# A change to a kernel

A Trainium2 kernel in raw Bass. Each change is traced through the code before it is run; then its result is given, and at the end why.

## The inputs

From the reference program:

~~~python
kernel_name = 'mk_conv_seq_d2_conv_nchw192_r2_9e36c9'
~~~

The reference program's inputs, by name, type and shape:

~~~text
x: float32 [8, 96, 64, 64]
L0_conv_plk_filter: float32 [96, 1, 17, 17]
L0_conv_bn1_gamma: float32 [96]
L0_conv_bn1_beta: float32 [96]
L0_conv_bn1_mean: float32 [96]
L0_conv_bn1_var: float32 [96]
L0_conv_pw_weight: float32 [96, 96]
L0_conv_bn2_gamma: float32 [96]
L0_conv_bn2_beta: float32 [96]
L0_conv_bn2_mean: float32 [96]
L0_conv_bn2_var: float32 [96]
L0_conv_se_w1: float32 [32, 96]
L0_conv_se_b1: float32 [32]
L0_conv_se_w2: float32 [96, 32]
L0_conv_se_b2: float32 [96]
L0_conv_gamma: float32 [1]
L1_conv_ln_g: float32 [96]
L1_conv_ln_b: float32 [96]
L1_conv_W_in: float32 [96, 384]
L1_conv_conv_w: float32 [192, 4]
L1_conv_conv_b: float32 [192]
L1_conv_W_xproj: float32 [192, 38]
L1_conv_W_dt: float32 [6, 192]
L1_conv_b_dt: float32 [192]
L1_conv_A_log: float32 [192, 16]
L1_conv_D: float32 [192]
L1_conv_W_out: float32 [192, 96]
~~~

## The kernel

This version passes the check below. Parts that the changes do not touch are left out, as marked.

~~~python
from contextlib import ExitStack
from functools import partial
import concourse.bass as bass
from concourse import mybir
F32 = mybir.dt.float32
BF16 = mybir.dt.bfloat16
ALU = mybir.AluOpType
ACT = mybir.ActivationFunctionType
AX_X = mybir.AxisListType.X
P = 128
B, C, H, W = 8, 96, 64, 64
L = H * W
BN_EPS = 1e-5
LN_EPS = 1e-5
K = 17
PAD = K // 2
XH = W // 2
SHIFTS = PAD + 1
CB = 4
BATCHES = C // CB
FCOLS = SHIFTS * 2
FROWS = 2 * K
CY, CX = 16, 4
ROWS = CY + 2 * PAD
CELLS = 2 * PAD // CX + 1
CELL = CELLS * CX
NCY = H // CY
NEAR = CELLS // 2
XC = W // CX
XP = XC + 2 * NEAR
YG = 4
NYG = CY // YG
DI = 192
HALF = DI // 2
DS = 16
DR = 6
DCONV = 4
T = 1024
SL = 512
NS = L // SL
CHUNKS = L // T
HALO = DCONV - 1
XN = T + 2 * HALO
GC = P // DS
UNITS = DI // GC
HU = UNITS // 2
QN = 32 // GC
ITERS = B * CHUNKS
EXP_LN = 6
LEAD = 8
POOL_UNITS = (2, 6, 10, 14, 18, 22)
def upper(ap):
    return ap.bitcast(BF16)[:, 1::2]
def upper3(ap):
    return ap.bitcast(BF16)[:, :, 1::2]
def wait(eng, sem, count, when=True):
    if when is True or not isinstance(when, (bool, int)) or when:
        eng.wait_ge(sem, count)
def over_slices(eng, *stages):
    most = max(lead for lead, _ in stages)
    def image(b, last=False):
        for s in range(NS):
            for lead, what in stages:
                if s + lead < NS:
                    what(b, s + lead)
                elif not last:
                    what(b + 1, s + lead - NS)
# ... lines 68 to 75 left out
def over_first(eng, *stages):
    most = max(lead for lead, _ in stages)
    for s in range(-most, NS):
        for lead, what in stages:
            if 0 <= s + lead < NS:
                what(0, s + lead)
def over_last(eng, *stages):
    most = max(lead for lead, _ in stages)
    for s in range(-most, NS):
        for lead, what in stages:
            if 0 <= s + lead < NS:
                what(s + lead)
def after(eng, sem, count):
    if not isinstance(count, int) or count > 0:
        eng.wait_ge(sem, count)
def load_exp_ln(nc):
    nc.scalar.add_instruction(mybir.InstLoadActFuncSet(name=nc.get_next_instruction_name(), act_func_set_id=EXP_LN, ins=[], outs=[]))
def convolution(nc, d, hs):
    with ExitStack() as ctx:
        def sb(name, shape, dt=F32):
            return ctx.enter_context(nc.sbuf_tensor(name, shape, dt))
        def sem(name):
            return ctx.enter_context(nc.semaphore(name))
# ... lines 99 to 114 left out
        pw = [ctx.enter_context(nc.psum_tensor(f"pw{i}", [P, SL], F32)) for i in range(2)]
        pc = [ctx.enter_context(nc.psum_tensor(f"pc{i}", [P, SL], F32)) for i in range(CB)]
# ... lines 117 to 133 left out
        NCONST = 3 + 3 + 4
        X_DMAS = 2 + 2 * 3
# ... lines 136 to 147 left out
                    def put(p, q, a, lo, n):
                        sp.dma_start(xraw[buf][p:p + n, q, :], rows[a, lo:lo + n, cols]).then_inc(x_in[buf], 16)
# ... lines 150 to 179 left out
                def take(s, buf):
                    nc.gpsimd.tensor_copy(part[buf][:, :, :], upper3(wide[:, :, bass.ds(s * (CB * CELL), CB * CELL)])).then_inc(part_ready, 1)
# ... lines 182 to 192 left out
                def evacuate_weights(s, buf, yg, batches_before):
                    bank = yg % 2
                    if batches_before is not None:
                        act.wait_ge(conv_done[buf], CB * batches_before)
                    act.wait_ge(w_ready, NYG * s + yg + 1)
                    src = pw[bank][:, 0:YG * CB * CELL].rearrange("p (y n o) -> p y n o", y=YG, o=CX)
                    to = toep[buf][:, :, yg * YG * CX:(yg + 1) * YG * CX].rearrange("p n (y o) -> p y n o", o=CX)
                    nc.scalar.copy(to, src).then_inc(w_evac[bank], 1)
# ... lines 201 to 253 left out
                def batch_norm(s, buf, loads):
                    dve.wait_ge(x_in[buf], 16 * X_DMAS * loads)
                    for c in range(CB):
                        at = s * CB + c
                        for h in range(2):
                            rows = slice(64 * h, 64 * h + 64)
                            src = xraw[buf][:, :, :].rearrange("p q (c b x) -> p q c b x", c=CB, b=B)
                            for k, cells in enumerate((slice(0, 1), slice(1, NCY - 1), slice(NCY - 1, NCY))):
                                last = nc.vector.tensor_scalar(xpad[buf][rows, c, cells, :, NEAR:NEAR + XC], src[:, cells, c, :, h::2],
                                                               scale[0:2 * ROWS, k, bass.ds(at, 1)], shift[0:2 * ROWS, k, bass.ds(at, 1)], ALU.mult, ALU.add)
                    last.then_inc(x_ready, 1)
# ... lines 265 to 273 left out
                def weights(s, buf, yg):
                    bank = yg % 2
                    if yg == 0:
                        pe.wait_ge(part_ready, s + 1)
                    pe.wait_ge(w_evac[bank], (NYG // 2) * s + yg // 2)
                    for r in range(YG):
                        for h in range(2):
                            last = nc.tensor.matmul(pw[bank][64 * h:64 * h + 64, r * CB * CELL:(r + 1) * CB * CELL],
                                                    bands[:, yg * YG + r, :, :].rearrange("p a y -> p (a y)"),
                                                    part[buf][:, h, :],
                                                    start=True, stop=True, skip_group_check=True)
                    last.then_inc(w_ready, 1)
# ... lines 286 to 305 left out
def tap_rows():
    pieces = []
    for tap in range(DCONV):
        lo = 0
        while lo < C:
            j, at = divmod(tap * C + lo, P)
            hi = min(C, lo + P - at)
            pieces.append((tap, lo, hi, j, at))
            lo = hi
    return pieces
def channel_rows():
    return [(0, 0, 0, 0, HALF), (0, HALF, 1, 0, P - HALF), (1, 0, 1, P - HALF, HALF), (1, 64, 1, P - HALF, HALF)]
# ... lines 318 to 329 left out
        for tap, lo, hi, j, at in tap_rows():
# ... lines 331 to 333 left out
        for col, at, h, lo, hi in channel_rows():
# ... lines 335 to 351 left out
def pointwise(nc, d, hs, gate, w):
    with ExitStack() as ctx:
        def sb(name, shape, dt=F32):
            return ctx.enter_context(nc.sbuf_tensor(name, shape, dt))
        def sem(name):
            return ctx.enter_context(nc.semaphore(name))
        HID = 32
        GROUPS = B * XH // 4
        GPB = GROUPS // B
# ... lines 361 to 380 left out
        pt = [ctx.enter_context(nc.psum_tensor(f"pt{i}", [P, SL], F32)) for i in range(2)]
        pp = [ctx.enter_context(nc.psum_tensor(f"pp{i}", [P, SL], F32)) for i in range(2)]
        ps = [ctx.enter_context(nc.psum_tensor(f"ps{i}", [P, SL], F32)) for i in range(2)]
# ... lines 384 to 402 left out
            def _(sp):
                for dst, src in loads:
                    sp.dma_start(dst, src).then_inc(p_in, 16)
                for b in range(B):
                    sp.wait_ge(gelu_done, GPB * (b + 1))
                    sp.dma_start(d["act_scr"][b], act_out[b % 2][:, :, :].rearrange("c y x -> c (y x)")).then_inc(g_out[b % 2], 16)
                for i in range(2):
                    sp.wait_ge(g_out[i], 16 * (B // 2))
            @block.gpsimd
            def _(pool):
                for dst, src in mixer.loads:
                    pool.dma_start(dst, src).then_inc(w_loaded, 16)
# ... lines 415 to 417 left out
                def mix(g):
                    pe.wait_ge(t_evac, g + 1)
                    if g >= 2:
                        pe.wait_ge(gelu_done, g - 1)
                    nc.tensor.matmul(pp[g % 2][0:C, :], wpw[:, :], ht[g % 2][:, :], start=True, stop=True).then_inc(mixed, 1)
# ... lines 423 to 507 left out
def normalise(nc, d, gate, w):
    RING = 8
    NX = 4
    with ExitStack() as ctx:
        def sb(name, shape, dt=F32):
            return ctx.enter_context(nc.sbuf_tensor(name, shape, dt))
        def sem(name):
            return ctx.enter_context(nc.semaphore(name))
# ... lines 516 to 528 left out
        px = [ctx.enter_context(nc.psum_tensor(f"px{i}", [P, SL], F32)) for i in range(NX)]
        pv = [ctx.enter_context(nc.psum_tensor(f"pv{i}", [P, SL], F32)) for i in range(NX)]
# ... lines 531 to 537 left out
        centred = sem("centred")
# ... lines 539 to 545 left out
        with nc.Block() as block:
# ... lines 547 to 552 left out
                def load(b, s):
                    r = s % RING
                    after(sp, added, NS * b + s - RING + 1)
                    sp.dma_start(h_in[:, r, :], d["act_scr"][b, :, s * SL:(s + 1) * SL]).then_inc(loaded[r], 16)
                    sp.dma_start(x_in[:, r, :], d["x_tok"][b, :, s * SL:(s + 1) * SL]).then_inc(loaded[r], 16)
# ... lines 558 to 570 left out
                def add(b, s):
                    r = s % RING
                    dve.wait_ge(loaded[r], 32 * (NS // RING * b + s // RING + 1))
                    after(dve, centred, NS * b + s - RING + 1)
                    nc.vector.scalar_tensor_tensor(x1[:, r, :], h_in[:, r, :], gate[:, bass.ds(b, 1)], x_in[:, r, :],
                                                   ALU.mult, ALU.add).then_inc(added, 1)
                def scale(b, s):
                    r = s % RING
                    dve.wait_ge(rs_ready, NS * b + s + 1)
                    after(dve, affine, NS * b + s - RING + 1)
                    nc.vector.scalar_tensor_tensor(xs[:, r, :], px[s % NX][0:C, :], lng[:, 0:1], rs[:, r, :],
                                                   ALU.mult, ALU.mult).then_inc(scaled, 1)
                def shift(b, s):
                    r = s % RING
                    dve.wait_ge(scaled, NS * b + s + 1)
                    after(dve, stored[r], 16 * (NS // RING * b + s // RING))
                    nc.vector.tensor_scalar(xo[:, r, :], xs[:, r, :], lng[:, 1:2], None, ALU.add).then_inc(affine, 1)
                over_first(dve, (5, add), (1, scale), (0, shift))
            @block.tensor
            def _(pe):
                pe.wait_ge(centrer_made, 1)
                def centre(b, s):
                    pe.wait_ge(added, NS * b + s + 1)
                    after(pe, scaled, NS * b + s - NX + 1)
                    nc.tensor.matmul(px[s % NX][0:C, :], centrer[:, :], x1[:, s % RING, :], start=True, stop=True).then_inc(centred, 1)
                def variance(b, s):
                    pe.wait_ge(squared, NS * b + s + 1)
                    after(pe, ln_ready, NS * b + s - NX + 1)
                    nc.tensor.matmul(pv[s % NX][0:C, :], averager[:, :], sq[:, s % RING, :], start=True, stop=True).then_inc(var_ready, 1)
                over_first(pe, (3, centre), (1, variance))
            @block.scalar
            def _(act):
                act.wait_ge(ln_set, 1)
                def square(b, s):
                    act.wait_ge(centred, NS * b + s + 1)
                    after(act, var_ready, NS * b + s - RING + 1)
                    nc.scalar.activation(sq[:, s % RING, :], px[s % NX][0:C, :], ACT.Square).then_inc(squared, 1)
                def invert(b, s):
                    r = s % RING
                    act.wait_ge(var_ready, NS * b + s + 1)
                    after(act, rs_ready, NS * b + s - RING + 1)
                    nc.scalar.activation(ln[:, r, :], pv[s % NX][0:C, :], ACT.Ln, bias=eps[:, 0:1]).then_inc(ln_ready, 1)
                    after(act, scaled, NS * b + s - RING + 1)
                    act.wait_ge(ln_ready, NS * b + s + 1)
                    nc.scalar.activation(rs[:, r, :], ln[:, r, :], ACT.Exp, scale=-0.5).then_inc(rs_ready, 1)
                def store(b, s):
                    act.wait_ge(affine, NS * b + s + 1)
                    act.dma_start(xn[b, :, HALO + s * SL:HALO + (s + 1) * SL], xo[:, s % RING, :]).then_inc(stored[s % RING], 16)
                over_first(act, (4, square), (2, invert), (0, store))
def scan(nc, d, w, gate_all):
    with ExitStack() as ctx:
        def sb(name, shape, dt=F32):
            return ctx.enter_context(nc.sbuf_tensor(name, shape, dt))
        def sem(name):
            return ctx.enter_context(nc.semaphore(name))
        def pair(name, make=None):
            return [(make or sem)(f"{name}{i}") for i in range(2)]
        DRIVE_LAG, SCAN_LAG, C_LAG = 1, 2, 3
        BY_POOL = POOL_UNITS
        POOL_QUADS = tuple(sorted({n % 8 // 2 for n in BY_POOL}))
        POOL_LEAD = 2
        NDA, NSLOT, NHR, NHC = 4, 3, 4, 6
        NBLK = SL // P
# ... lines 634 to 663 left out
        ntok = sb("ntok", [P, NBLK, C])
        squares = sb("squares", [P, NBLK, C])
        nout = sb("nout", [C, SL])
        u_ps = [ctx.enter_context(nc.psum_tensor(f"u_ps{i}", [P, 2 * SL], F32)) for i in range(NSLOT)]
        y_ps = ctx.enter_context(nc.psum_tensor("y_ps", [P, SL], F32))
        prep_ps = ctx.enter_context(nc.psum_tensor("prep_ps", [P, SL], F32))
# ... lines 670 to 683 left out
        prep_out = sem("prep_out")
# ... lines 685 to 702 left out
        y_sum = sem("y_sum")
        gated = sem("gated")
        projected = sem("projected")
        res_ready = sem("res_ready")
# ... lines 707 to 709 left out
        centred = sem("centred_first")
        tokens_out = sem("tokens_out")
        norm_step = sem("norm_step")
        tokens_scaled = sem("tokens_scaled")
        turned_back = sem("turned_back_first")
        norm_out = sem("norm_out")
        norm_stored = sem("norm_stored_first")
        CARRY_AT = 10
        SKIP_AT = 3
        NPREP = 10
        PART = (slice(0, SL), slice(SL, T), slice(T, T + SL))
        HALVES = (slice(0, T), slice(T, T + SL))
        SILU_AT = 0
        LOW_AT = 1
        DT_AT = (3, 4, 5)
        CONV_AT = ((13, 14, 14), (15, 16, 16), (17, 18, 18))
        SUM_AT = (7, 8, 9)
        U_AT = (10, 12)
        BSPLIT_AT = 5
        XN_AT = 0
        FIRST_LOAD_AT = 13
        BC_AT, B_RAW_AT, B_SPLIT_STORE_AT, STACK_AT = 4, 5, 7, 8
        B_AT = (11, 13)
        C_AT = (14, 16, 18, 20)
        DT_STORE_AT = (10, 12)
        U_STORE_AT = (12, 14)
        TAP_ROWS = tap_rows()
        NG = UNITS // 8
        SLICE_AT, Z_AT = 15, (21, 22)
        SUM_Y_AT, PROJECT_AT, RES_AT, OUT_STORE_AT = (0, 10), 11, 12, 13
        NORM_IN_AT, NORM_GATE_AT, CENTRE_AT, TOKENS_AT, SQUARE_AT, SCALE_AT = 5, 10, 12, 13, 14, 15
        TURN_AT, NORM_OUT_AT, NORM_STORE_AT = 20, 21, 22
        NORM_PASSES = 2 * (ITERS - CHUNKS)
        CHANNELS = (slice(0, SL), slice(SL, SL + SL // 2))
        SLICE_DMAS = 7
        Y_STORE_AT = tuple(8 * (g + 1) + 1 if g < NG - 1 else UNITS for g in range(NG))
        NPD = len(BY_POOL)
        NDD = UNITS - NPD
        def by_dve(n):
            return sum(1 for m in range(n) if m not in BY_POOL)
        def by_pool(n):
            return n - by_dve(n)
        def drives(n, pn):
            return NDD * pn + by_dve(n + 1)
        def pool_drives(n, pn):
            return NPD * pn + by_pool(n + 1)
        def group(n):
            return n // 8, n % 8 // 2, n % 2
        def place(n, dr):
            g = NG * dr + n // 8
            return g % 2, g // 2 + 1
        def earlier(lag, u, n, it, dr):
            if isinstance(u, int) and u < lag:
                return None
            if n >= lag:
                return u - lag, n - lag, it, dr
            return u - lag, n - lag + UNITS, it - (1 - dr), 1 - dr
        def later(lead, u, n, it, dr):
            if n + lead < UNITS:
                return u + lead, n + lead, it, dr
            return u + lead, n + lead - UNITS, it + dr, 1 - dr
        OUT_LAG = 2 * CHUNKS
        def slice_of(it):
            return it // CHUNKS - 1, (it + 1) % CHUNKS * T
        def norm_slice(it, dr):
            return it // CHUNKS + 1, it * 3 % CHUNKS * T + dr * SL
        def run(eng, *tasks):
            def ahead(kind, pn):
                for m in range(UNITS):
                    for has, what in tasks:
                        if has == kind:
                            what(m, pn, 0, pn, (False, False))
# ... lines 782 to 819 left out
        with nc.Block() as block:
            @block.sync
            def _(sp):
                def ready(*counts):
                    return [c if isinstance(c, int) else sp.snap(sp.to_reg(c)) for c in counts]
                def tokens(it, dr):
                    return it % CHUNKS * T if dr == 0 else it % CHUNKS * -T + (CHUNKS - 1) * T
                def rows_by_four(scr, g):
                    return scr[g, :, :, :].rearrange("c b t -> c (b t)").unsqueeze(1).broadcast_to([32, 4, 2 * T])
                def load_dt(u, n, it, dr):
                    pn = 2 * it + dr
                    stored, free = ready(16 * 4 * (pn + 1), u - 8)
                    if n == 0:
                        sp.wait_ge(dt_stored[0], stored)
                    if n == 16:
                        sp.wait_ge(dt_stored[1], stored)
                    wait(sp, decay_ready, free, not isinstance(u, int) or u >= 16)
                    r, _ = place(n, dr)
                    sp.dma_start(dt_rep[r][:, :, :].rearrange("p b t -> p (b t)"), rows_by_four(d["dt_scr"][dr], n // 8)).then_inc(dt_in[r], 16)
# ... lines 839 to 852 left out
                def front(u, n, it, dr):
                    if isinstance(u, int) and u == 0:
                        sp.wait_ge(u_in[0], 16)
                    if n % 8 == 3:
                        load_dt(*later(5, u, n, it, dr))
                    if n % 8 == 5:
                        load_u(*later(3, u, n, it, dr))
                def conv(m, pn, it, dr, beside):
                    if m == XN_AT:
                        counts = (16 * (pn - 1) if beside[1] else 16 * (NORM_PASSES + 1), NPREP * (pn - 1) + 3)
                        stored, done = ready(*counts)
                        it = it if isinstance(it, int) else it % ITERS
                        wait(sp, prep_done, done, not isinstance(pn, int) or pn > 0)
                        wait(sp, norm_stored, stored, not isinstance(pn, int) or pn > 1)
                        for tap, lo, hi, j, at in TAP_ROWS:
                            first = tokens(it, dr) + (tap if dr == 0 else 2 * HALO - tap)
                            sp.dma_start(xn[at:at + hi - lo, j, :], d["xn_scr"][it // CHUNKS, lo:hi, bass.ds(first, T)]).then_inc(xn_in, 16)
                def prep(m, pn, it, dr, beside):
                    first = isinstance(pn, int) and pn == 0
                    bc = d["bc_scr"][dr]
# ... lines 873 to 905 left out
                    for h in range(2):
                        if m == DT_STORE_AT[h]:
                            made, free = ready(NPREP * pn + 9 + h, UNITS * (pn - 1))
                            sp.wait_ge(prep_out, made)
                            wait(sp, decay_ready, free, not first)
                            for j in range(4):
# ... lines 912 to 929 left out
                def back(m, p, it, dr):
                    if m in Y_STORE_AT:
                        g = Y_STORE_AT.index(m)
                        made, = ready(NG * p + g + 1)
                        sp.wait_ge(y_ready, made)
                        for b in range(2):
                            for i in range(2):
                                at = 32 * (2 * b + i)
                                row = 32 * (2 * g + b)
                                sp.dma_start(d["y_scr"][dr][it // CHUNKS, row:row + 32, bass.ds(tokens(it, dr) + i * SL, SL)],
                                             y_sb[at:at + 32, :]).then_inc(y_stored, 16)
                def gate(m, k, it, dr, norming):
                    if m == SLICE_AT:
                        image, at = slice_of(it)
# ... lines 944 to 950 left out
                        for to, scr in ((y_fwd, d["y_scr"][0]), (y_bwd, d["y_scr"][1])):
                            sp.dma_start(to[:, 0:SL], scr[image, 0:P, bass.ds(at, SL)]).then_inc(slice_in, 16)
                            for s in range(2):
                                sp.dma_start(to[64 * s:64 * s + 64, SL:], scr[image, P:DI, bass.ds(at + s * (SL // 2), SL // 2)]).then_inc(slice_in, 16)
                def slice_out(m, k, it, dr, norming):
                    if m == OUT_STORE_AT:
                        image, at = slice_of(it)
                        made, = ready(k + 1)
                        sp.wait_ge(res_ready, made)
                        sp.dma_start(d["out"][image, :, bass.ds(at + dr * SL, SL)], res[:, :]).then_inc(out_stored, 16)
                def norm(m, p, it, dr, slicing):
                    if m == NORM_IN_AT:
                        image, at = norm_slice(it, dr)
                        free, = ready(p + 1)
                        sp.wait_ge(centred, free)
                        sp.dma_start(gate_now[:, :], gate_all[:, bass.ds(image, 1)]).then_inc(norm_in, 16)
                        sp.dma_start(nh[:, :], d["act_scr"][image, :, bass.ds(at, SL)]).then_inc(norm_in, 16)
                        sp.dma_start(nx[:, :], d["x_tok"][image, :, bass.ds(at, SL)]).then_inc(norm_in, 16)
                    if m == NORM_STORE_AT:
                        image, at = norm_slice(it, dr)
                        made, = ready(p + 1)
                        sp.wait_ge(norm_out, made)
                        sp.dma_start(d["xn_scr"][image, :, bass.ds(at + HALO, SL)], nout[:, :]).then_inc(norm_stored, 16)
                run(sp, ("front", front), ("prep", prep), ("conv", conv), ("back", back), ("gate", gate), ("norm", norm), ("slice", slice_out))
                LAST = 2 * ITERS
                sp.wait_ge(norm_in, 48 * NORM_PASSES)
                sp.wait_ge(norm_stored, 16 * (NORM_PASSES + 1))
                sp.wait_ge(y_stored, 16 * 4 * NG * LAST)
                sp.wait_ge(slice_in, 16 * SLICE_DMAS * (LAST - OUT_LAG + 1))
                sp.wait_ge(out_stored, 16 * (LAST - OUT_LAG))
                sp.wait_ge(xn_in, 96 * (LAST + 2))
                sp.wait_ge(b_raw_in, 16 * (LAST + 1))
# ... lines 983 to 996 left out
            def _(pe):
                def front(u, n, it, dr):
# ... lines 999 to 1007 left out
                    for i in range(2):
                        sl = slice(i * SL, (i + 1) * SL)
                        mm = nc.tensor.matmul(u_ps[nv % NSLOT][:, sl], w["spread"][:, q, :], upper(stack_b[drv][:, sl]), start=True, stop=True)
                    mm.then_inc(b_spread, 1)
                def back(m, p, it, dr):
                    if m == UNITS:
# ... lines 1014 to 1030 left out
                                at = 32 * (2 * b + i)
                                if g < 2:
                                    rows, cols, steps = slice(0, P), slice(64 * g + 32 * b, 64 * g + 32 * b + 32), PART[i]
                                else:
                                    rows, cols, steps = slice(64 * i, 64 * i + 64), slice(P + 32 * b, P + 32 * b + 32), PART[2]
                                nc.tensor.matmul(y_ps[at:at + 32, :], w["skip"][rows, cols], xa[dr][rows, steps], start=False, stop=False)
                def conv(m, pn, it, dr, beside):
                    for g, j in ((g, j) for g in range(3) for j in range(3) if CONV_AT[g][j] == m):
                        if j == 0:
                            if g == 0:
                                pe.wait_ge(xn_in, 96 * (pn + 1))
                            wait(pe, prep_out, NPREP * pn + g, not isinstance(pn, int) or pn + g > 0)
                            if g == 0 and beside[1]:
                                pe.wait_ge(tokens_out, pn - 1)
                            elif g == 0 and beside[0]:
                                pe.wait_ge(res_ready, pn - 1 - OUT_LAG)
                        if g < 2:
                            mm = nc.tensor.matmul(prep_ps[:, :], w["conv"][:, j, 0:P], xn[:, j, PART[g]], start=(j == 0), stop=(j == 2))
                        else:
                            for s in range(2):
                                mm = nc.tensor.matmul(prep_ps[64 * s:64 * s + 64, :], w["conv"][:, j, P:DI], xn[:, j, PART[s]],
                                                      start=(j == 0), stop=(j == 2))
                        if j == 2:
                            mm.then_inc(prep_done, 1)
                def prep(m, pn, it, dr, beside):
                    if m == LOW_AT:
                        pe.wait_ge(silu_done, pn + 1)
                        pe.wait_ge(prep_out, NPREP * pn + 3)
                        if beside[0]:
                            pe.wait_ge(gated, 2 * (pn - 1 - OUT_LAG) + 1)
                        for s in range(2):
                            nc.tensor.matmul(prep_ps[64 * s:64 * s + 64, :], w["low"][:, 0, :], xa[dr][:, PART[s]], start=True, stop=False)
                        for s in range(2):
                            rows = slice(64 * s, 64 * s + 64)
                            mm = nc.tensor.matmul(prep_ps[rows, :], w["low"][rows, 1, :], xa[dr][rows, PART[2]], start=False, stop=True)
                        mm.then_inc(prep_done, 1)
                    if m in DT_AT:
                        g = DT_AT.index(m)
                        pe.wait_ge(prep_out, NPREP * pn + 4 + g)
                        if g < 2:
                            rows = slice(64 * g, 64 * g + DR)
                            mm = nc.tensor.matmul(prep_ps[:, :], w["dt"][rows, 0:P], low[rows, :], start=True, stop=True)
                        else:
                            for s in range(2):
                                rows = slice(64 * s, 64 * s + DR)
                                mm = nc.tensor.matmul(prep_ps[64 * s:64 * s + 64, :], w["dt"][rows, P:DI], low[rows, :], start=True, stop=True)
                        mm.then_inc(prep_done, 1)
                    if m in SUM_AT:
                        g = SUM_AT.index(m)
                        pe.wait_ge(prep_out, NPREP * pn + 7 + g)
                        pe.wait_ge(soft_step, 2 * (2 * pn + g // 2) + 2)
                        nc.tensor.matmul(prep_ps[:, :], w["ident"][:, :], soft[:, PART[g]], start=True, stop=False)
                        nc.tensor.matmul(prep_ps[:, :], w["ident"][:, :], dt_sb[:, PART[g]], start=False, stop=True).then_inc(prep_done, 1)
                def gate(m, k, it, dr, norming):
                    if m == Z_AT[0]:
                        pe.wait_ge(slice_in, 16 * SLICE_DMAS * (k + 1))
                        if norming:
                            pe.wait_ge(norm_out, k + OUT_LAG)
                        else:
                            pe.wait_ge(prep_out, NPREP * (k + OUT_LAG + 1) + 3)
                        nc.tensor.matmul(prep_ps[:, :], w["z"][:, 0:P], xz[:, :], start=True, stop=True).then_inc(z_made, 1)
                    if m == Z_AT[1]:
                        pe.wait_ge(z_out, 2 * k + 1)
                        for s in range(2):
                            mm = nc.tensor.matmul(prep_ps[64 * s:64 * s + 64, 0:SL // 2], w["z"][:, P:DI], xz[:, s * (SL // 2):(s + 1) * (SL // 2)],
                                                  start=True, stop=True)
                        mm.then_inc(z_made, 1)
                def slice_out(m, k, it, dr, norming):
                    for h in range(2):
                        if m == SUM_Y_AT[h]:
                            if h == 0:
                                pe.wait_ge(slice_in, 16 * SLICE_DMAS * (k + 1))
                                pe.wait_ge(z_out, 2 * (k + 1))
                            else:
                                pe.wait_ge(prep_out, NPREP * (k + OUT_LAG + 2))
                            to = prep_ps[:, 0:SL // (h + 1)]
                            nc.tensor.matmul(to, w["ident"][:, :], y_fwd[:, CHANNELS[h]], start=True, stop=False)
                            nc.tensor.matmul(to, w["ident"][:, :], y_bwd[:, CHANNELS[h]], start=False, stop=True).then_inc(y_sum, 1)
                    if m == PROJECT_AT:
                        pe.wait_ge(gated, 2 * k + 2)
                        for s in range(2):
                            cols = slice(s * (SL // 2), (s + 1) * (SL // 2))
                            nc.tensor.matmul(prep_ps[0:C, cols], w["out"][:, 0, :], y_bwd[:, cols], start=True, stop=False)
                            mm = nc.tensor.matmul(prep_ps[0:C, cols], w["out"][:, 1 + s, :], y_bwd[:, SL:], start=False, stop=True)
                        mm.then_inc(projected, 1)
                def norm(m, p, it, dr, slicing):
                    if m == CENTRE_AT:
                        pe.wait_ge(norm_in, 48 * (p + 1))
                        pe.wait_ge(centrer_gated, p + 1)
                        if slicing:
                            pe.wait_ge(res_ready, p - OUT_LAG + 1)
                        else:
                            pe.wait_ge(prep_out, NPREP * (p + 2))
                        for j in range(NBLK):
                            to, tok = prep_ps[:, j * C:(j + 1) * C], slice(j * P, (j + 1) * P)
                            nc.tensor.matmul(to, nh[:, tok], gated_centrer[:, :], start=True, stop=False)
                            mm = nc.tensor.matmul(to, nx[:, tok], w["centrer"][:, :], start=False, stop=True)
                        mm.then_inc(centred, 1)
                    if m == TURN_AT:
                        pe.wait_ge(tokens_scaled, p + 1)
                        pe.wait_ge(prep_out, NPREP * (p + 2) + 3)
                        for j in range(NBLK):
                            mm = nc.tensor.matmul(prep_ps[0:C, j * P:(j + 1) * P], ntok[:, j, :], w["ident"][:, :], start=True, stop=True)
                        mm.then_inc(turned_back, 1)
                run(pe, ("front", front), ("back", back), ("prep", prep), ("slice", slice_out), ("norm", norm), ("conv", conv), ("gate", gate))
            @block.scalar
            def _(act):
                def front(u, n, it, dr):
                    g, q, b = group(n)
                    by_pool_here = n in BY_POOL
# ... lines 1141 to 1148 left out
                    to = u_ps[n % NSLOT] if by_pool_here else decay[n % NDA]
                    nc.scalar.activation(to[:, :], dt_rep[r][:, b, :], ACT.Exp, scale=w["a"][:, col:col + 1]).then_inc(decay_ready, 1)
                    if n == CARRY_AT:
                        _, _, itv, drv = earlier(CARRY_AT + 1, u, n, it, dr)
                        at = drv * UNITS + (itv % CHUNKS) // (CHUNKS - 1) * ((2 - drv) * UNITS)
                        nc.scalar.copy(carry[:, drv, :], ends[:, :, :].rearrange("p d n -> p (d n)")[:, bass.ds(at, UNITS)]).then_inc(carried, 1)
                    if (was := earlier(NDA, u, n, it, dr)) is not None:
                        v, nv, itv, drv = was
# ... lines 1157 to 1159 left out
                        act.wait_ge(scanned, v + 1)
                        nc.scalar.copy(ends[:, drv, nv:nv + 1], hring[nv % NHR][:, end:end + 1]).then_inc(kept, 1)
                def conv(m, pn, it, dr, beside):
                    for g in range(3):
                        if m == CONV_AT[g][-1] + 1:
                            wait(act, silu_done, pn, pn)
                            act.wait_ge(prep_done, NPREP * pn + g + 1)
                            nc.scalar.activation(xc[:, PART[g]], prep_ps[:, :], ACT.Identity,
                                                 bias=w["conv_b"][:, g // 2:g // 2 + 1]).then_inc(prep_out, 1)
                def prep(m, pn, it, dr, beside):
                    if m == SILU_AT:
                        wait(act, y_ready, NG * (pn - 1), pn)
                        wait(act, u_ready, 2 * (pn - 1), pn)
                        act.wait_ge(prep_out, NPREP * pn + 3)
                        nc.scalar.activation(xa[dr][:, :], xc[:, :], ACT.Silu).then_inc(silu_done, 1)
                        if beside[0]:
                            act.wait_ge(z_out, 2 * (pn - OUT_LAG))
                            nc.scalar.activation(z_sb[:, :], z_sb[:, :], ACT.Silu).then_inc(z_silu, 1)
                        load_exp_ln(nc)
                    if m == LOW_AT + 1:
                        act.wait_ge(prep_done, NPREP * pn + 4)
                        wait(act, bc_stored, 32 * pn, pn)
                        nc.scalar.copy(low[:, :], prep_ps[:, :]).then_inc(prep_out, 1)
                    if m - 1 in DT_AT:
                        g = DT_AT.index(m - 1)
                        h = g // 2
                        if g != 1:
                            wait(act, u_ready, 2 * (pn - 1) + h + 1, pn)
                            wait(act, dt_stored[h], 64 * pn, pn)
                            wait(act, u_stored[h], 64 * pn, pn)
                        act.wait_ge(prep_done, NPREP * pn + 5 + g)
                        nc.scalar.activation(soft[:, PART[g]], prep_ps[:, :], ACT.Abs, bias=w["dt_b"][:, h:h + 1])
                        nc.scalar.activation(dt_sb[:, PART[g]], prep_ps[:, :], ACT.Relu, bias=w["dt_b"][:, h:h + 1]).then_inc(prep_out, 1)
                        if g >= 1:
                            act.wait_ge(prep_out, NPREP * pn + 5 + g)
                            nc.scalar.activation(soft[:, HALVES[h]], soft[:, HALVES[h]], ACT.Exp, scale=-1.0).then_inc(soft_step, 1)
                            act.wait_ge(soft_step, 2 * (2 * pn + h) + 1)
                            nc.scalar.activation(soft[:, HALVES[h]], soft[:, HALVES[h]], ACT.Ln, bias=1.0).then_inc(soft_step, 1)
                    if m - 1 in SUM_AT:
                        g = SUM_AT.index(m - 1)
                        act.wait_ge(prep_done, NPREP * pn + 8 + g)
                        nc.scalar.copy(dt_sb[:, PART[g]], prep_ps[:, :]).then_inc(prep_out, 1)
                def back(n, p, it, dr):
                    if n == 0 or n % 8:
                        return
                    g = n // 8 - 1
                    act.wait_ge(summed, NHC + UNITS * p + n)
                    act.wait_ge(y_stored, 64 * (NG * p + g))
                    nc.scalar.copy(y_sb[:, :], y_ps[:, :]).then_inc(y_ready, 1)
                def gate(m, k, it, dr, norming):
                    if m == Z_AT[0] + 1:
                        wait(act, gated, 2 * k, k)
                        act.wait_ge(z_made, 2 * k + 1)
                        nc.scalar.copy(z_sb[:, 0:SL], prep_ps[:, :]).then_inc(z_out, 1)
                    if m == Z_AT[1] + 1:
                        act.wait_ge(z_made, 2 * k + 2)
                        nc.scalar.copy(z_sb[:, SL:], prep_ps[:, 0:SL // 2]).then_inc(z_out, 1)
                def slice_out(m, k, it, dr, norming):
                    if m == RES_AT:
                        act.wait_ge(projected, k + 1)
                        wait(act, out_stored, 16 * k, k)
                        nc.scalar.copy(res[:, :], prep_ps[0:C, :]).then_inc(res_ready, 1)
                def norm(m, p, it, dr, slicing):
                    if m == NORM_GATE_AT:
                        act.wait_ge(norm_in, 48 * (p + 1))
                        act.wait_ge(centred, p + 1)
                        nc.scalar.activation(gated_centrer[:, :], w["centrer"][:, :], ACT.Copy, scale=gate_now[:, 0:1]).then_inc(centrer_gated, 1)
                    if m == TOKENS_AT:
                        act.wait_ge(turned_back, p + 1)
                        act.wait_ge(centred, p + 2)
                        nc.scalar.copy(ntok[:, :, :], prep_ps[:, 0:NBLK * C].rearrange("p (j c) -> p j c", j=NBLK)).then_inc(tokens_out, 1)
                    if m == SQUARE_AT:
                        act.wait_ge(tokens_out, p + 1)
                        for j in range(NBLK):
                            mm = nc.scalar.activation(squares[:, j, :], ntok[:, j, :], ACT.Square, accum_out=nstat[:, 0, j:j + 1])
                        mm.then_inc(norm_step, 1)
                    if m == SCALE_AT:
                        act.wait_ge(norm_step, 3 * p + 1)
                        nc.scalar.activation(nstat[:, 1, :], nstat[:, 0, :], ACT.Ln, bias=neps[:, 0:1], scale=1.0 / C).then_inc(norm_step, 1)
                        act.wait_ge(norm_step, 3 * p + 2)
                        nc.scalar.activation(nstat[:, 2, :], nstat[:, 1, :], ACT.Exp, scale=-0.5).then_inc(norm_step, 1)
                        act.wait_ge(norm_step, 3 * p + 3)
                        for j in range(NBLK):
                            mm = nc.scalar.activation(ntok[:, j, :], ntok[:, j, :], ACT.Copy, scale=nstat[:, 2, j:j + 1])
                        mm.then_inc(tokens_scaled, 1)
                    if m == NORM_OUT_AT:
                        act.wait_ge(turned_back, p + 2)
                        act.wait_ge(norm_stored, 16 * (p + 1))
                        nc.scalar.activation(nout[:, :], prep_ps[0:C, :], ACT.Identity, bias=w["lng"][:, 1:2], scale=w["lng"][:, 0:1]).then_inc(norm_out, 1)
                act.wait_ge(zeroed, 1)
                load_exp_ln(nc)
                run(act, ("back", back), ("prep", prep), ("slice", slice_out), ("norm", norm), ("conv", conv), ("gate", gate), ("front", front))
            @block.vector
            def _(dve):
                nc.vector.memset(ends[:, 0:2, :], 0.0).then_inc(carried, 1)
                nc.vector.memset(carry[:, :, :], 0.0).then_inc(summed, NHC)
                nc.vector.memset(ends[:, 2, :], 0.0).then_inc(zeroed, 1)
                nc.vector.memset(neps[:, :], LN_EPS).then_inc(centred, 1)
                nc.vector.memset(ntok[:, 0, 0:1], 0.0).then_inc(turned_back, 1)
                nc.vector.memset(nout[:, 0:1], 0.0).then_inc(norm_stored, 16)
                dve.wait_ge(zeroed, 1)
                def drive(v, nv, itv, drv):
                    if nv in BY_POOL:
                        return
                    g, q, b = group(nv)
                    slot = u_ps[nv % NSLOT]
                    r, loads = place(nv, drv)
                    if nv % 8 == 0:
                        dve.wait_ge(u_in[r], 16 * (NG * itv + loads))
                    dve.wait_ge(b_spread, drives(nv, 2 * itv + drv))
                    nc.vector.tensor_tensor(slot[:, :], slot[:, :], u_rep[r][:, b, :], ALU.mult).then_inc(drive_ready, 1)
# ... lines 1271 to 1286 left out
                def front(u, n, it, dr):
                    if (was := earlier(DRIVE_LAG, u, n, it, dr)) is not None:
                        drive(*was)
                    if (was := earlier(SCAN_LAG, u, n, it, dr)) is not None:
                        scan_unit(*was)
                def slice_out(m, k, it, dr, norming):
                    for h in range(2):
                        if m == SUM_Y_AT[h]:
                            dve.wait_ge(y_sum, 2 * k + h + 1)
                            if h == 0:
                                dve.wait_ge(z_silu, k + 1)
                            nc.vector.tensor_tensor(y_bwd[:, CHANNELS[h]], prep_ps[:, 0:SL // (h + 1)], z_sb[:, CHANNELS[h]], ALU.mult).then_inc(gated, 1)
                run(dve, ("front", front), ("slice", slice_out))
            @block.gpsimd
            def _(pool):
                def drive(v, nv, itv, drv):
                    if nv not in BY_POOL:
                        return
                    g, q, b = group(nv)
                    r, loads = place(nv, drv)
                    k = by_pool(nv)
                    pool.wait_ge(u_in[r], 16 * (NG * itv + loads))
                    pool.wait_ge(b_in[q], 16 * (2 * itv + drv + 1))
                    was = BY_POOL[k - 2] if k >= 2 else [m for m in BY_POOL if by_pool(m) % 2 == k][-1] - UNITS
                    wait(pool, scanned, v - (nv - was) + 1, not isinstance(v, int) or v >= nv - was)
                    nc.gpsimd.tensor_tensor(drive_p[k % 2][:, :], u_rep[r][:, b, :], b_rep[q][:, :], ALU.mult).then_inc(pool_drive, 1)
                def front(u, n, it, dr):
                    drive(*later(POOL_LEAD, u, n, it, dr))
                    if (was := earlier(C_LAG, u, n, it, dr)) is None:
                        return
                    v, nv, itv, drv = was
                    q = group(nv)[1]
                    if nv < 8 and nv % 2 == 0:
                        pool.wait_ge(c_in[q], 16 * (2 * itv + drv + 1))
                    pool.wait_ge(scanned, v + 1)
                    pool.wait_ge(summed, v + 1)
                    nc.gpsimd.tensor_tensor(hc[nv % NHC][:, :], hring[nv % NHR][:, :], c_rep[q][:, :],
                                            ALU.mult).then_inc(c_applied, 1)
                def prep(m, pn, it, dr, beside):
                    for h in range(2):
                        if m == U_AT[h]:
                            pool.wait_ge(prep_out, NPREP * pn + 9 + h)
                            pool.wait_ge(silu_done, pn + 1)
                            nc.gpsimd.tensor_tensor(soft[:, HALVES[h]], dt_sb[:, HALVES[h]], xa[dr][:, HALVES[h]], ALU.mult).then_inc(u_ready, 1)
                    if m == BSPLIT_AT:
                        pool.wait_ge(b_raw_in, 16 * (pn + 1))
                        nc.gpsimd.tensor_tensor(b3[:, 1, :], b3[:, 0, :], upper(b3[:, 0, :]), ALU.subtract).then_inc(b_split, 1)
                        pool.wait_ge(b_split, 2 * pn + 1)
                        nc.gpsimd.tensor_tensor(b3[:, 2, :], b3[:, 1, :], upper(b3[:, 1, :]), ALU.subtract).then_inc(b_split, 1)
                run(pool, ("front", front), ("prep", prep))
def output(nc, d):
    with ExitStack() as ctx:
        def sb(name, shape, dt=F32):
            return ctx.enter_context(nc.sbuf_tensor("last_" + name, shape, dt))
        def sem(name):
            return ctx.enter_context(nc.semaphore("last_" + name))
        R = 4
        NO = 4
# ... lines 1345 to 1353 left out
        pz = [ctx.enter_context(nc.psum_tensor(f"pz{i}", [P, 2 * SL], F32)) for i in range(2)]
        po = [ctx.enter_context(nc.psum_tensor(f"po{i}", [P, SL], F32)) for i in range(NO)]
# ... lines 1356 to 1358 left out
        y_sum = sem("y_sum")
        z_made = sem("z_made")
        z_silu = sem("z_silu")
        gated = sem("gated")
        projected = sem("projected")
        res_ready = sem("res_ready")
# ... lines 1365 to 1369 left out
                def load(s):
                    r = s % R
                    after(sp, y_sum, s - R + 1)
                    after(sp, z_made, s - R + 1)
                    sl = slice(s * SL, (s + 1) * SL)
                    for t, src in ((yf, d["y_scr"][0]), (yb, d["y_scr"][1])):
                        sp.dma_start(t[:, r, :, :], src[B - 1, :, sl].rearrange("(h c) t -> c h t", h=2)).then_inc(o_loaded[r], 16)
                    sp.dma_start(xz[:, r, :], d["xn_scr"][B - 1, :, HALO + s * SL:HALO + (s + 1) * SL]).then_inc(o_loaded[r], 16)
# ... lines 1378 to 1381 left out
            def _(pool):
                def add(s):
                    r = s % R
                    pool.wait_ge(o_loaded[r], 48 * (s // R + 1))
                    after(pool, gated, s - R + 1)
                    nc.gpsimd.tensor_tensor(ys[:, r, :, :], yf[:, r, :, :], yb[:, r, :, :], ALU.add).then_inc(y_sum, 1)
                over_last(pool, (0, add))
# ... lines 1389 to 1391 left out
                def make_z(s):
                    pe.wait_ge(o_loaded[s % R], 48 * (s // R + 1))
                    after(pe, z_silu, s - 1)
                    for h in range(2):
                        last = nc.tensor.matmul(pz[s % 2][0:HALF, h * SL:(h + 1) * SL], w_z[:, h * HALF:(h + 1) * HALF],
                                                xz[:, s % R, :], start=True, stop=True)
                    last.then_inc(z_made, 1)
                def project(s):
                    pe.wait_ge(gated, s + 1)
                    after(pe, res_ready, s - NO + 1)
                    for h in range(2):
                        last = nc.tensor.matmul(po[s % NO][0:C, :], w_out[:, h, :], yg[:, s % R, h, :], start=(h == 0), stop=(h == 1))
                    last.then_inc(projected, 1)
# ... lines 1405 to 1407 left out
                def gate(s):
                    act.wait_ge(z_made, s + 1)
                    after(act, gated, s - R + 1)
                    nc.scalar.activation(sz[:, s % R, :, :].rearrange("p h t -> p (h t)"), pz[s % 2][0:HALF, :], ACT.Silu).then_inc(z_silu, 1)
                def store(s):
                    r = s % R
                    act.wait_ge(projected, s + 1)
                    after(act, o_stored[r], 16 * (s // R))
                    nc.scalar.copy(res[:, r, :], po[s % NO][0:C, :]).then_inc(res_ready, 1)
                    act.wait_ge(res_ready, s + 1)
                    act.dma_start(d["out"][B - 1, :, s * SL:(s + 1) * SL], res[:, r, :]).then_inc(o_stored[r], 16)
                over_last(act, (3, gate), (0, store))
            @block.vector
            def _(dve):
                def multiply(s):
                    r = s % R
                    dve.wait_ge(y_sum, s + 1)
                    dve.wait_ge(z_silu, s + 1)
                    after(dve, projected, s - R + 1)
                    nc.vector.tensor_tensor(yg[:, r, :, :], ys[:, r, :, :], sz[:, r, :, :], ALU.mult).then_inc(gated, 1)
                over_last(dve, (0, multiply))
def mixer_weights(nc, ctx):
    shapes = {"conv": ([P, 3, DI], F32), "z": ([C, DI], F32), "out": ([P, 3, C], F32), "ident": ([P, P], F32), "low": ([P, 2, 64], F32), "dt": ([64 + DR, DI], F32),
              "a": ([P, UNITS], F32),
              "spread": ([3 * DS, QN, P], BF16), "gather": ([P, 32], F32),
              "conv_b": ([P, 2], F32), "dt_b": ([P, 2], F32), "skip": ([P, DI], F32),
              "centrer": ([C, C], F32), "lng": ([C, 2], F32)}
    return {n: ctx.enter_context(nc.sbuf_tensor("w_" + n, s, t)) for n, (s, t) in shapes.items()}
def vision_mixer_kernel(nc, d):
    d["act_scr"] = nc.dram_tensor("act_scr", [B, C, L], F32, kind="Internal").ap()
    d["xn_scr"] = nc.dram_tensor("xn_scr", [B, C, L + 2 * HALO], F32, kind="Internal").ap()
    d["y_scr"] = [nc.dram_tensor(f"y_scr{i}", [B, DI, L], F32, kind="Internal").ap() for i in range(2)]
    d["dt_scr"] = [nc.dram_tensor(f"dt_scr{i}", [DI // 64, 32, 2, T], F32, kind="Internal").ap() for i in range(2)]
    d["u_scr"] = [nc.dram_tensor(f"u_scr{i}", [DI // 64, 32, 2, T], F32, kind="Internal").ap() for i in range(2)]
    d["split_scr"] = [nc.dram_tensor(f"split_scr{i}", [3, P, P], F32, kind="Internal").ap() for i in range(2)]
    d["bc_scr"] = [nc.dram_tensor(f"bc_scr{i}", [2 * DS, T], F32, kind="Internal").ap() for i in range(2)]
    with ExitStack() as ctx:
        w = mixer_weights(nc, ctx)
        with nc.sbuf_tensor("gate", [C, B], F32) as gate:
            with nc.sbuf_tensor("hs", [P, C * B * XH], F32) as hs:
# ... lines 1448 to 1506 left out
def kernel(**inputs):
# ... lines 1508 to 1512 left out
    for name, a in layout({k: np.asarray(v) for k, v in inputs.items()}).items():
        arrays["in_" + name] = a
        drams[name] = nc.dram_tensor("in_" + name, a.shape, mybir.dt.from_np(a.dtype), kind="ExternalInput").ap()
    drams["out"] = nc.dram_tensor("out", (B, C, L), F32, kind="ExternalOutput").ap()
# ... lines 1517 to 1520 left out
~~~

## The check

Each version is built for the chip and then run in the instruction-level simulator with its race detector on. The run must end, and the outputs must be finite and agree with the reference within bounds. A version can fail by a data race, a semaphore race, a deadlock, NaN or inf, wrong values, a read of memory that it has not written, or a refusal by the build. The simulator fills memory that was never written with NaN and refuses most reads of bytes that still belong to an earlier tile.

## Change 1, to the kernel above

~~~diff
--- before.py
+++ after.py
@@ -736,8 +736,8 @@
         TAP_ROWS = tap_rows()
         NG = UNITS // 8
         SLICE_AT, Z_AT = 15, (21, 22)
-        SUM_Y_AT, PROJECT_AT, RES_AT, OUT_STORE_AT = (0, 10), 11, 12, 13
-        NORM_IN_AT, NORM_GATE_AT, CENTRE_AT, TOKENS_AT, SQUARE_AT, SCALE_AT = 5, 10, 12, 13, 14, 15
+        SUM_Y_AT, PROJECT_AT, RES_AT, OUT_STORE_AT = (0, 2), 10, 11, 12
+        NORM_IN_AT, NORM_GATE_AT, CENTRE_AT, TOKENS_AT, SQUARE_AT, SCALE_AT = 5, 10, (11, 12), 13, 14, 15
         TURN_AT, NORM_OUT_AT, NORM_STORE_AT = 20, 21, 22
         NORM_PASSES = 2 * (ITERS - CHUNKS)
         CHANNELS = (slice(0, SL), slice(SL, SL + SL // 2))
@@ -1067,6 +1067,8 @@
                     if m in DT_AT:
                         g = DT_AT.index(m)
                         pe.wait_ge(prep_out, NPREP * pn + 4 + g)
+                        if g == 0 and beside[0]:
+                            pe.wait_ge(gated, 2 * (pn - 1 - OUT_LAG) + 2)
                         if g < 2:
                             rows = slice(64 * g, 64 * g + DR)
                             mm = nc.tensor.matmul(prep_ps[:, :], w["dt"][rows, 0:P], low[rows, :], start=True, stop=True)
@@ -1102,30 +1104,33 @@
                                 pe.wait_ge(slice_in, 16 * SLICE_DMAS * (k + 1))
                                 pe.wait_ge(z_out, 2 * (k + 1))
                             else:
-                                pe.wait_ge(prep_out, NPREP * (k + OUT_LAG + 2))
+                                pe.wait_ge(prep_out, NPREP * (k + OUT_LAG + 1) + 4)
                             to = prep_ps[:, 0:SL // (h + 1)]
                             nc.tensor.matmul(to, w["ident"][:, :], y_fwd[:, CHANNELS[h]], start=True, stop=False)
                             nc.tensor.matmul(to, w["ident"][:, :], y_bwd[:, CHANNELS[h]], start=False, stop=True).then_inc(y_sum, 1)
                     if m == PROJECT_AT:
                         pe.wait_ge(gated, 2 * k + 2)
+                        pe.wait_ge(prep_out, NPREP * (k + OUT_LAG + 2))
                         for s in range(2):
                             cols = slice(s * (SL // 2), (s + 1) * (SL // 2))
                             nc.tensor.matmul(prep_ps[0:C, cols], w["out"][:, 0, :], y_bwd[:, cols], start=True, stop=False)
                             mm = nc.tensor.matmul(prep_ps[0:C, cols], w["out"][:, 1 + s, :], y_bwd[:, SL:], start=False, stop=True)
                         mm.then_inc(projected, 1)
                 def norm(m, p, it, dr, slicing):
-                    if m == CENTRE_AT:
+                    if m == CENTRE_AT[0]:
                         pe.wait_ge(norm_in, 48 * (p + 1))
                         pe.wait_ge(centrer_gated, p + 1)
                         if slicing:
                             pe.wait_ge(res_ready, p - OUT_LAG + 1)
                         else:
                             pe.wait_ge(prep_out, NPREP * (p + 2))
-                        for j in range(NBLK):
+                    for j in range(NBLK):
+                        if m == CENTRE_AT[j // 2]:
                             to, tok = prep_ps[:, j * C:(j + 1) * C], slice(j * P, (j + 1) * P)
                             nc.tensor.matmul(to, nh[:, tok], gated_centrer[:, :], start=True, stop=False)
                             mm = nc.tensor.matmul(to, nx[:, tok], w["centrer"][:, :], start=False, stop=True)
-                        mm.then_inc(centred, 1)
+                            if j == NBLK - 1:
+                                mm.then_inc(centred, 1)
                     if m == TURN_AT:
                         pe.wait_ge(tokens_scaled, p + 1)
                         pe.wait_ge(prep_out, NPREP * (p + 2) + 3)
~~~

### Trace

**1. Hunks in order.**
- Schedule constants: the second `SUM_Y_AT` moves from 10 to 2, `PROJECT_AT` 11→10, `RES_AT` 12→11, `OUT_STORE_AT` 13→12. `CENTRE_AT` becomes the tuple (11, 12). All of these use the bank `prep_ps` or `res`.
- PE `prep`, DT part: a wait on `gated` at g == 0 when `beside[0]`.
- PE `slice_out`: the h == 1 wait on `prep_out` drops to `NPREP*(k+OUT_LAG+1)+4`. PROJECT gains `prep_out >= NPREP*(k+OUT_LAG+2)`.
- PE `norm`: the four centre blocks are split two at m = 11 and two at m = 12, with `centred` incremented after j = 3.

**2. Numbering.** OUT_LAG = 2·4 = 8 and NPREP = 10. LOW waits `gated >= 2*(pn-1-OUT_LAG)+1`. With k = pn − 9 this is 2k+1, the increment after the h = 0 product. So pn = k+9 beside a slice k, and p = pn − 1 for norm. The body of `run` is partly left out; these relations come from the printed counts, which agree with one another: the gate's `NPREP*(k+OUT_LAG+1)+3` is the last conv evacuation of pass pn. Evacuations of one pass give 1..3 conv, 4 low, 5..7 DT, 8..10 SUM.

**3. Is the h = 1 sum at m = 2 free to overwrite `prep_ps`?** PE order is: m = 0 y sum h = 0, m = 1 LOW, m = 2 y sum h = 1, m = 3 DT g = 0. For k = 0, pn = 9, the new wait is 10·9+4 = 94. That count is reached by `nc.scalar.copy(low[:, :], prep_ps[:, :]).then_inc(prep_out, 1)`, so ACT has finished reading LOW. LOW itself waited `gated >= 1`, so DVE had finished with h = 0. For a middle k = 20, pn = 29, the wait is 294, again LOW's own evacuation. The bank is free.

**4. Can DT overwrite the h = 1 sum before DVE reads it?** DVE's product waits `y_sum >= 2k+2` and increments `gated` to 2k+2. DT g = 0 now waits `2*(pn-1-OUT_LAG)+2` = 2k+2: for pn = 9 that is 2, for pn = 29 it is 42. DT g = 1, 2 follow on the same queue and each waits for the evacuation of the DT before it. The Trainium skill's PSUM page warns that a PE write beside a VectorE read of one bank and quadrant raises a collision; this wait keeps them apart. ACT's DT read follows `prep_done`, later still.

**5. Data of the moved sum.** It reads `y_fwd` and `y_bwd` columns 512:768, loaded under `slice_in >= 16*SLICE_DMAS*(k+1)`, which PE waited for at h = 0. DVE reads `z_sb[:, CHANNELS[1]]` without a fresh z wait. Is it silu'd yet? ACT's silu covers all of `z_sb[:, :]`, and DVE waited `z_silu >= k+1` at m = 0. DVE then overwrites `y_bwd[:, 512:768]`, ordered after the matmul's `y_sum`. The operands keep one PSUM input and one SBUF input on VectorE, as at h = 0.

**6. Does the earlier place close a cycle?** PE m = 2 slice needs ACT m = 2 prep (LOW copy). That needs PE m = 1 and `bc_stored`, which carries the previous pass's count, 32·pn. PE m = 1 needs `gated` 2k+1 from DVE m = 0, needing PE m = 0 and ACT m = 0 silu. ACT reaches m = 2 after its fronts at m = 0 and 1; the printed `kept` copies there need units 4 and 5 scanned, which DVE scans at m = −2 and −1. DVE m = 2 does its front before the slice: drive of unit 9, scan of unit 8. It then waits for PE m = 2, where the slice follows front and back. ACT's front at m = 2 comes after prep and is not needed for the LOW copy. PE m = 3 DT then waits for DVE m = 2. No edge points to a later m on the printed lines. The waits in PE front/back, ACT front and `scan_unit` are partly left out, so their exact lags are not checked.

**7. PROJECT at m = 10.** It overwrites `prep_ps` after SUM g = 2 (m = 9), whose reader is ACT's copy at m = 10. The added wait 10·(k+10) = 10·(pn+1) is count 10 of pass pn; for k = 0 it is 100, exactly that copy. This replaces the protection formerly carried by the h = 1 wait. `gated >= 2k+2` makes both halves of `y_bwd` ready. ACT at m = 10 runs prep before anything that needs PROJECT, so PE's wait can be met.

**8. RES and store.** ACT m = 11 waits `projected >= k+1` and `out_stored >= 16k`. SP at m = 12 waits `res_ready >= k+1` and stores. First trip: 1, 0, 1. The next RES needs the previous store, issued at SP m = 12 of the previous pass. The next SP load of `y_bwd` is at m = 15, after PROJECT's place; its guards are left out, but no printed move brings a reader later.

**9. First centre half at m = 11.** `centrer_gated >= p+1` comes from ACT m = 10, after `norm_in`, whose loads SP issues at m = 5. With a slice, `res_ready >= p-8+1` = k+1 means ACT has read the projection. ACT does RES at m = 11 without needing CENTRE. Without a slice, `prep_out >= 10*(p+2)` = 10·(pn+1) covers SUM's last reader. So the bank is free either way.

**10. Does the split leave an accumulation group broken?** NBLK = 4, so j//2 = 0, 0, 1, 1. Each j opens with `start=True` and closes with `stop=True` in adjacent matmuls, so a later start clearing bits does not hurt a closed group. The PSUM page says only bits are cleared, data stays. Columns end at 4·96 = 384 of 512. At m = 12 PE prep, slice, conv and gate have no `prep_ps` matmul (7–9, 10, 13+, 21+), so nothing falls between the halves. `mm` is bound before `if j == NBLK - 1`, and the increment fires once per pass.

**11. Readers and reuse around the split.** ACT TOKENS at 13 waits `centred >= p+2` (initial 1 plus p+1), after j = 3. PE matmuls complete in program order, so that covers the m = 11 pair. `nh`, `nx` and `gated_centrer` are rewritten only after the next `centred >= p+1` waits, which the last half satisfies. Conv at m = 13 still waits `tokens_out`, or `res_ready >= pn-1-8`; conv's pn is p+2, so that is k+1.

**12. Last trip and semaphores.** The last slice is k = 2·32−8−1 = 55: PROJECT wants 10·65 = 650, which pass 64's prep supplies; the final `xn_in >= 96*(LAST+2)` and `b_raw_in >= 16*(LAST+1)` show prep running through pass 64. `gated` and `y_sum` each have one incrementing engine, so no wait can be met by a different increment.

**13. Weighing.** The riskiest new access is the y sum at m = 2 between LOW and DT in `prep_ps`. It is closed before by `prep_out` …+4 and after by DT's `gated` …+2. PROJECT's lost protection is restored by its own wait. The remaining doubt is in the unprinted front and back waits. Forecast: the version passes.

Verdict before the run: it passes the check (chance of passing: 91 in 100).

### Result

The version passed the check. It also gave the right result on a Trainium2 chip.

## Why change 1 passed

A near version failed with a data race:

~~~text
PsumBankConflict: PSUM bank conflict (core 0): DVE READ(prep_ps) and the earlier PE WRITE(prep_ps) both use PSUM bank 7, partitions 0-31, and nothing orders them: the earlier instruction is PE instruction #3292 and engine DVE is only synchronized with PE instructions through #3281.
Prior Instruction I-6130 :  PE Matmult out=[dt.float32@prep_ps_set+352:[[512, 128], [1, 96]]] in=[dt.float32@gated_centrer_set:[[96, 96], [1, 96]], dt.float32@nh_set+128:[[512, 96], [1, 128]]] start_tensor_calc=True stop_tensor_calc=False tile_size=(128, 128) tile_position=(0, 0) 
[cut]
~~~

From that version to this one (the hunks that bear on the fault; 5 others are left out):

~~~diff
--- before.py
+++ after.py
@@ -737,8 +737,7 @@
         NG = UNITS // 8
         SLICE_AT, Z_AT = 15, (21, 22)
-        SUM_Y_AT, PROJECT_AT, RES_AT, OUT_STORE_AT = (0, 10), 13, 14, 15
-        NORM_IN_AT, NORM_GATE_AT, CENTRE_AT, TOKENS_AT, SQUARE_AT, SCALE_AT = 5, 10, 11, 12, 13, 14
+        SUM_Y_AT, PROJECT_AT, RES_AT, OUT_STORE_AT = (0, 2), 10, 11, 12
+        NORM_IN_AT, NORM_GATE_AT, CENTRE_AT, TOKENS_AT, SQUARE_AT, SCALE_AT = 5, 10, (11, 12), 13, 14, 15
         TURN_AT, NORM_OUT_AT, NORM_STORE_AT = 20, 21, 22
-        CENTRED_AT = (SL // 2, 0)
         NORM_PASSES = 2 * (ITERS - CHUNKS)
         CHANNELS = (slice(0, SL), slice(SL, SL + SL // 2))
@@ -1069,4 +1068,6 @@
                         g = DT_AT.index(m)
                         pe.wait_ge(prep_out, NPREP * pn + 4 + g)
+                        if g == 0 and beside[0]:
+                            pe.wait_ge(gated, 2 * (pn - 1 - OUT_LAG) + 2)
                         if g < 2:
                             rows = slice(64 * g, 64 * g + DR)
@@ -1118,16 +1118,18 @@
                         mm.then_inc(projected, 1)
                 def norm(m, p, it, dr, slicing):
-                    if m == CENTRE_AT:
+                    if m == CENTRE_AT[0]:
                         pe.wait_ge(norm_in, 48 * (p + 1))
                         pe.wait_ge(centrer_gated, p + 1)
-                        pe.wait_ge(prep_out, NPREP * (p + 2))
-                        for j in range(NBLK):
-                            if j == 2 and slicing:
-                                pe.wait_ge(gated, 2 * (p - OUT_LAG) + 2)
-                            at = CENTRED_AT[j // 2] + j % 2 * C
-                            to, tok = prep_ps[:, at:at + C], slice(j * P, (j + 1) * P)
+                        if slicing:
+                            pe.wait_ge(res_ready, p - OUT_LAG + 1)
+                        else:
+                            pe.wait_ge(prep_out, NPREP * (p + 2))
+                    for j in range(NBLK):
+                        if m == CENTRE_AT[j // 2]:
+                            to, tok = prep_ps[:, j * C:(j + 1) * C], slice(j * P, (j + 1) * P)
                             nc.tensor.matmul(to, nh[:, tok], gated_centrer[:, :], start=True, stop=False)
                             mm = nc.tensor.matmul(to, nx[:, tok], w["centrer"][:, :], start=False, stop=True)
-                        mm.then_inc(centred, 1)
+                            if j == NBLK - 1:
+                                mm.then_inc(centred, 1)
                     if m == TURN_AT:
                         pe.wait_ge(tokens_scaled, p + 1)
~~~

The riskiest place is a PE write into `prep_ps` while DVE still reads the second y sum there. The sum now sits at m = 2, and the next PE write is DT at m = 3. Before it stands `pe.wait_ge(gated, 2 * (pn - 1 - OUT_LAG) + 2)`, which is 2k+2, the increment of DVE's second product.

The near version shows what such a wait prevents. There the sum was at m = 10 and the centre at 11. Blocks j = 0 and 1 went to columns 256 to 447, and only `if j == 2 and slicing:` waited on `gated`. The message names PE's write at `prep_ps_set+352` from `nh_set+128`, that is j = 1. The DVE read is likely the product of columns 0:256, because DVE was synchronized only through PE #3281 while the write is #3292. Disjoint columns did not help: by the PSUM page, accesses collide per bank and quadrant, and the message likewise names bank 7, partitions 0-31.

In this version the centre while slicing waits `pe.wait_ge(res_ready, p - OUT_LAG + 1)`. That count follows PROJECT, which itself waits `gated` 2k+2. The sum is then long read.

The trace in hindsight. Step 4 decided it, with step 9 for the centre. The recounted values agree: `prep_out` 94 and 294, `gated` 2 and 42, PROJECT 100 and 650, centre columns ending at 384. Step 2 rested on `run`, which is partly left out; step 6 on unprinted front, back and `scan_unit` waits; step 8 on the unprinted guards of the slice load. The passing run, and the right result on the chip, settle the doubt of step 6 about a cycle. The near version on a chip: not run.

To carry over. When work on a shared PSUM bank is moved in a schedule, find the last reader on another engine before each PE write and check that a wait covers it, even if the columns are disjoint, because collisions count per bank and quadrant.
